# Filler matrix products on the tensor engine during the token scatter and the expert segment loop

A Trainium2 kernel in raw Bass, reviewed for correctness before it was run.

## The reference

~~~python
import numpy as np
import jax
import jax.numpy as jnp
def _softmax(x, axis=-1):
    return jax.nn.softmax(x, axis=axis)
def _gelu(x):
    return jax.nn.gelu(x, approximate=True)
def _silu(x):
    return jax.nn.silu(x)
def _sigmoid(x):
    return jax.nn.sigmoid(x)
def _layernorm(x, axis=-1, eps=1e-05):
    m = jnp.mean(x, axis=axis, keepdims=True)
    v = jnp.var(x, axis=axis, keepdims=True)
    return (x - m) / jnp.sqrt(v + eps)
def _scatter_add(tgt, idx, src, axis=0):
    return tgt.at[idx].add(src)
def _segment_sum(src, seg, n):
    return jax.ops.segment_sum(src, seg, n)
kernel_name = 'mk_gps_d1_gnn_r8_e2eb9b'
def setup_inputs(seed: int=0):
    np.random.seed(seed)
    _w = jnp.asarray
    def _rec_inputs():
        import jax
        import jax.numpy as jnp
        _gk = jax.random.key(seed)
        x = -0.0003713 + 1 * jax.random.normal(jax.random.fold_in(_gk, 1), (6250, 256), jnp.float32)
        _s = jax.random.randint(jax.random.fold_in(_gk, 2), (50000,), 0, 6250, jnp.int32)
        _d = jax.random.randint(jax.random.fold_in(_gk, 3), (50000,), 0, 6250, jnp.int32)
        _loop = jnp.arange(6250, dtype=jnp.int32)
        src = jnp.concatenate([_s, _d, _loop])
        dst = jnp.concatenate([_d, _s, _loop])
        _o = jnp.argsort(dst, stable=True)
        src = src[_o]
        dst = dst[_o]
        edge_attr_64 = 0.000189758 + 1.00013 * jax.random.normal(jax.random.fold_in(_gk, 12), (106250, 64), jnp.float32)
        return (x, src, dst, edge_attr_64)
    x, src, dst, edge_attr_64 = _rec_inputs()
    def _L0_gnn_setup():
        import jax, jax.numpy as jnp
        import numpy as np
        N_NODES = 6250
        N_EDGES = 100000
        NODE_IN = 256
        EDGE_OUT = 64
        GLOBAL_IN = 128
        NODE_OUT = 256
        HIDDEN = 512
        N_GRAPHS = 64
        key = jax.random.key(seed)
        ks = jax.random.split(key, 8)
        x = jax.random.normal(ks[0], (N_NODES, NODE_IN), dtype=jnp.float32)
        edge_index = jax.random.randint(ks[1], (2, N_EDGES), 0, N_NODES, dtype=jnp.int64)
        edge_attr = jax.random.normal(ks[2], (N_EDGES, EDGE_OUT), dtype=jnp.float32)
        u = jax.random.normal(ks[3], (N_GRAPHS, GLOBAL_IN), dtype=jnp.float32)
        batch = jnp.sort(jax.random.randint(ks[4], (N_NODES,), 0, N_GRAPHS, dtype=jnp.int64))
        in_dim = NODE_IN + EDGE_OUT + GLOBAL_IN
        b1s = 1.0 / np.sqrt(in_dim)
        b2s = 1.0 / np.sqrt(HIDDEN)
        W1 = jax.random.uniform(ks[5], (in_dim, HIDDEN), dtype=jnp.float32, minval=-b1s, maxval=b1s)
        b1 = jnp.zeros((HIDDEN,), dtype=jnp.float32)
        W2 = jax.random.uniform(ks[6], (HIDDEN, NODE_OUT), dtype=jnp.float32, minval=-b2s, maxval=b2s)
        b2 = jnp.zeros((NODE_OUT,), dtype=jnp.float32)
        return {'x': x, 'edge_index': edge_index, 'edge_attr': edge_attr, 'u': u, 'batch': batch, 'W1': W1, 'b1': b1, 'W2': W2, 'b2': b2}
    _L0_gnn_all = _L0_gnn_setup()
    _L0_gnn_in = {k: v for k, v in _L0_gnn_all.items() if k in ('u', 'W1', 'b1', 'W2', 'b2')}
    del _L0_gnn_all
    def _L0_mix_setup():
        import jax, jax.numpy as jnp
        import numpy as np
        EMB, HEADS, DEPTH, SEQ, BATCH = (256, 8, 4, 1024, 4)
        DH = EMB // HEADS
        FF = 4 * EMB
        EPS = 1e-05
        def _layernorm(x, g, b):
            mu = x.mean(-1, keepdims=True)
            var = ((x - mu) ** 2).mean(-1, keepdims=True)
            return (x - mu) * jax.lax.rsqrt(var + EPS) * g + b
        def _linear_attn(x, Wq, Wk, Wv, Wo, bo):
            b, n, dm = x.shape
            split = lambda t: t.reshape(b, n, HEADS, DH).transpose(0, 2, 1, 3)
            scale = DH ** (-0.25)
            q = jax.nn.softmax(split(x @ Wq) * scale, axis=-1)
            k = jax.nn.softmax(split(x @ Wk) * scale, axis=-2)
            v = split(x @ Wv)
            context = jnp.einsum('bhnd,bhne->bhde', k, v)
            out = jnp.einsum('bhnd,bhde->bhne', q, context)
            out = out.transpose(0, 2, 1, 3).reshape(b, n, dm)
            return out @ Wo + bo
        def _forward(x, Wq, Wk, Wv, Wo, bo, ln1_g, ln1_b, W1, b1, W2, b2, ln2_g, ln2_b):
            for i in range(DEPTH):
                h = _layernorm(x, ln1_g[i], ln1_b[i])
                x = x + _linear_attn(h, Wq[i], Wk[i], Wv[i], Wo[i], bo[i])
                h = _layernorm(x, ln2_g[i], ln2_b[i])
                x = x + (jax.nn.gelu(h @ W1[i] + b1[i], approximate=False) @ W2[i] + b2[i])
            return x
        key = jax.random.key(seed)
        ks = jax.random.split(key, 8)
        w = lambda k, shape: jax.random.normal(k, shape, dtype=jnp.float32) * 0.02
        D = DEPTH
        return {'x': jax.random.normal(ks[0], (BATCH, SEQ, EMB), dtype=jnp.float32), 'Wq': w(ks[1], (D, EMB, EMB)), 'Wk': w(ks[2], (D, EMB, EMB)), 'Wv': w(ks[3], (D, EMB, EMB)), 'Wo': w(ks[4], (D, EMB, EMB)), 'bo': jnp.zeros((D, EMB), jnp.float32), 'ln1_g': jnp.ones((D, EMB), jnp.float32), 'ln1_b': jnp.zeros((D, EMB), jnp.float32), 'W1': w(ks[5], (D, EMB, FF)), 'b1': jnp.zeros((D, FF), jnp.float32), 'W2': w(ks[6], (D, FF, EMB)), 'b2': jnp.zeros((D, EMB), jnp.float32), 'ln2_g': jnp.ones((D, EMB), jnp.float32), 'ln2_b': jnp.zeros((D, EMB), jnp.float32)}
    _L0_mix_all = _L0_mix_setup()
    _L0_mix_in = {k: v for k, v in _L0_mix_all.items() if k in ('Wq', 'Wk', 'Wv', 'Wo', 'bo', 'ln1_g', 'ln1_b', 'W1', 'b1', 'W2', 'b2', 'ln2_g', 'ln2_b')}
    del _L0_mix_all
    def _L0_ffn_setup():
        import jax, jax.numpy as jnp
        import numpy as np
        B, K, D = (512, 16, 256)
        E = 32
        H = int(D * 0.25)
        key = jax.random.key(seed)
        ks = jax.random.split(key, 7)
        d_rs = D ** (-0.5)
        h_rs = H ** (-0.5)
        x = jax.random.normal(ks[0], (B, K, D), dtype=jnp.float32)
        router_w = jax.random.uniform(ks[1], (E, D), jnp.float32, -d_rs, d_rs)
        router_b = jax.random.uniform(ks[2], (E,), jnp.float32, -d_rs, d_rs)
        W1 = jax.random.uniform(ks[3], (E, D, H), jnp.float32, -h_rs, h_rs)
        b1 = jax.random.uniform(ks[4], (E, H), jnp.float32, -h_rs, h_rs)
        W2 = jax.random.uniform(ks[5], (E, H, D), jnp.float32, -d_rs, d_rs)
        b2 = jax.random.uniform(ks[6], (E, D), jnp.float32, -d_rs, d_rs)
        return {'x': x, 'router_w': router_w, 'router_b': router_b, 'W1': W1, 'b1': b1, 'W2': W2, 'b2': b2}
    _L0_ffn_all = _L0_ffn_setup()
    _L0_ffn_in = {k: v for k, v in _L0_ffn_all.items() if k in ('router_w', 'router_b', 'W1', 'b1', 'W2', 'b2')}
    del _L0_ffn_all
    return {'x': x, 'src': src, 'dst': dst, 'edge_attr_64': edge_attr_64, 'L0_gnn_u': _L0_gnn_in['u'], 'L0_gnn_W1': _L0_gnn_in['W1'], 'L0_gnn_b1': _L0_gnn_in['b1'], 'L0_gnn_W2': _L0_gnn_in['W2'], 'L0_gnn_b2': _L0_gnn_in['b2'], 'L0_mix_Wq': _L0_mix_in['Wq'], 'L0_mix_Wk': _L0_mix_in['Wk'], 'L0_mix_Wv': _L0_mix_in['Wv'], 'L0_mix_Wo': _L0_mix_in['Wo'], 'L0_mix_bo': _L0_mix_in['bo'], 'L0_mix_ln1_g': _L0_mix_in['ln1_g'], 'L0_mix_ln1_b': _L0_mix_in['ln1_b'], 'L0_mix_W1': _L0_mix_in['W1'], 'L0_mix_b1': _L0_mix_in['b1'], 'L0_mix_W2': _L0_mix_in['W2'], 'L0_mix_b2': _L0_mix_in['b2'], 'L0_mix_ln2_g': _L0_mix_in['ln2_g'], 'L0_mix_ln2_b': _L0_mix_in['ln2_b'], 'L0_ffn_router_w': _L0_ffn_in['router_w'], 'L0_ffn_router_b': _L0_ffn_in['router_b'], 'L0_ffn_W1': _L0_ffn_in['W1'], 'L0_ffn_b1': _L0_ffn_in['b1'], 'L0_ffn_W2': _L0_ffn_in['W2'], 'L0_ffn_b2': _L0_ffn_in['b2']}
def reference(x, src, dst, edge_attr_64, L0_gnn_u, L0_gnn_W1, L0_gnn_b1, L0_gnn_W2, L0_gnn_b2, L0_mix_Wq, L0_mix_Wk, L0_mix_Wv, L0_mix_Wo, L0_mix_bo, L0_mix_ln1_g, L0_mix_ln1_b, L0_mix_W1, L0_mix_b1, L0_mix_W2, L0_mix_b2, L0_mix_ln2_g, L0_mix_ln2_b, L0_ffn_router_w, L0_ffn_router_b, L0_ffn_W1, L0_ffn_b1, L0_ffn_W2, L0_ffn_b2):
    import jax
    import jax.numpy as jnp
    def _L0_gnn_ref(x, edge_index, edge_attr, u, batch, W1, b1, W2, b2):
        import jax, jax.numpy as jnp
        import numpy as np
        N_NODES = 6250
        N_EDGES = 100000
        NODE_IN = 256
        EDGE_OUT = 64
        GLOBAL_IN = 128
        NODE_OUT = 256
        HIDDEN = 512
        N_GRAPHS = 64
        n = x.shape[0]
        src = edge_index[0]
        sums = jax.ops.segment_sum(edge_attr, src, num_segments=n)
        counts = jax.ops.segment_sum(jnp.ones((edge_attr.shape[0],), edge_attr.dtype), src, num_segments=n)
        edge_attr_agg = sums / jnp.maximum(counts, 1.0)[:, None]
        u_expanded = u[batch]
        combined = jnp.concatenate([x, edge_attr_agg, u_expanded], axis=1)
        h = jax.nn.relu(combined @ W1 + b1)
        return h @ W2 + b2
    def _L0_mix_ref(x, Wq, Wk, Wv, Wo, bo, ln1_g, ln1_b, W1, b1, W2, b2, ln2_g, ln2_b):
        import jax, jax.numpy as jnp
        import numpy as np
        EMB, HEADS, DEPTH, SEQ, BATCH = (256, 8, 4, 1024, 4)
        DH = EMB // HEADS
        FF = 4 * EMB
        EPS = 1e-05
        def _layernorm(x, g, b):
            mu = x.mean(-1, keepdims=True)
            var = ((x - mu) ** 2).mean(-1, keepdims=True)
            return (x - mu) * jax.lax.rsqrt(var + EPS) * g + b
        def _linear_attn(x, Wq, Wk, Wv, Wo, bo):
            b, n, dm = x.shape
            split = lambda t: t.reshape(b, n, HEADS, DH).transpose(0, 2, 1, 3)
            scale = DH ** (-0.25)
            q = jax.nn.softmax(split(x @ Wq) * scale, axis=-1)
            k = jax.nn.softmax(split(x @ Wk) * scale, axis=-2)
            v = split(x @ Wv)
            context = jnp.einsum('bhnd,bhne->bhde', k, v)
            out = jnp.einsum('bhnd,bhde->bhne', q, context)
            out = out.transpose(0, 2, 1, 3).reshape(b, n, dm)
            return out @ Wo + bo
        def _forward(x, Wq, Wk, Wv, Wo, bo, ln1_g, ln1_b, W1, b1, W2, b2, ln2_g, ln2_b):
            for i in range(DEPTH):
                h = _layernorm(x, ln1_g[i], ln1_b[i])
                x = x + _linear_attn(h, Wq[i], Wk[i], Wv[i], Wo[i], bo[i])
                h = _layernorm(x, ln2_g[i], ln2_b[i])
                x = x + (jax.nn.gelu(h @ W1[i] + b1[i], approximate=False) @ W2[i] + b2[i])
            return x
        return _forward(x, Wq, Wk, Wv, Wo, bo, ln1_g, ln1_b, W1, b1, W2, b2, ln2_g, ln2_b)
    def _L0_ffn_ref(x, router_w, router_b, W1, b1, W2, b2):
        import jax, jax.numpy as jnp
        import numpy as np
        B, K, D = (512, 16, 256)
        E = 32
        H = int(D * 0.25)
        xf = x.reshape(-1, D)
        logits = xf @ router_w.T + router_b
        idx = jnp.argmax(logits, axis=-1)
        w1t = jnp.take(W1, idx, axis=0)
        h = jnp.einsum('nd,ndh->nh', xf, w1t) + jnp.take(b1, idx, axis=0)
        h = jax.nn.relu(h)
        w2t = jnp.take(W2, idx, axis=0)
        out = jnp.einsum('nh,nhd->nd', h, w2t) + jnp.take(b2, idx, axis=0)
        out = jax.nn.relu(out)
        return out.reshape(x.shape)
    edge_index = jnp.stack([src, dst])
    batch0 = jnp.zeros((6250,), jnp.int32)
    xn = _layernorm(x, axis=-1)
    x = x + _L0_gnn_ref(xn, edge_index, edge_attr_64, L0_gnn_u, batch0, L0_gnn_W1, L0_gnn_b1, L0_gnn_W2, L0_gnn_b2) + _L0_mix_ref(xn[None], L0_mix_Wq, L0_mix_Wk, L0_mix_Wv, L0_mix_Wo, L0_mix_bo, L0_mix_ln1_g, L0_mix_ln1_b, L0_mix_W1, L0_mix_b1, L0_mix_W2, L0_mix_b2, L0_mix_ln2_g, L0_mix_ln2_b)[0]
    x = x + _L0_ffn_ref(_layernorm(x, axis=-1)[None], L0_ffn_router_w, L0_ffn_router_b, L0_ffn_W1, L0_ffn_b1, L0_ffn_W2, L0_ffn_b2)[0]
    return x
_drawn_inputs = setup_inputs
def setup_inputs(seed=0):
    import zlib
    import numpy as np
    out = dict(_drawn_inputs(seed))
    spreads = {'L0_gnn_b1': (0.0, 0.309),
     'L0_gnn_b2': (0.0, 0.1),
     'L0_mix_bo': (0.0, 0.1),
     'L0_mix_ln1_g': (1.0, 0.6),
     'L0_mix_ln1_b': (0.0, 0.529),
     'L0_mix_b1': (0.0, 0.1),
     'L0_mix_b2': (0.0, 0.1),
     'L0_mix_ln2_g': (1.0, 0.582),
     'L0_mix_ln2_b': (0.0, 0.457)}
    factors = {'edge_attr_64': 3.968,
     'L0_mix_Wq': 31.351,
     'L0_mix_Wk': 31.097,
     'L0_ffn_b1': 8.0,
     'L0_ffn_b2': 4.688}
    for name, (base, spread) in spreads.items():
        noise = np.random.default_rng([zlib.crc32(name.encode()), seed]).standard_normal(out[name].shape)
        drawn = base * np.exp(spread * noise) if base else spread * noise
        out[name] = jnp.asarray(drawn.astype(out[name].dtype))
    for name, factor in factors.items():
        out[name] = (out[name] * factor).astype(out[name].dtype)
    return out
~~~

## The kernel before

This version passed the check below.

Parts that the change does not touch are left out, as marked.

~~~python
from contextlib import ExitStack
import concourse.bass as bass
from concourse import mybir
F32 = mybir.dt.float32
F32R = mybir.dt.float32r
I32 = mybir.dt.int32
U16 = mybir.dt.uint16
BF16 = mybir.dt.bfloat16
U32 = mybir.dt.uint32
ALU = mybir.AluOpType
ACT = mybir.ActivationFunctionType
AX = mybir.AxisListType.X
P = 125
TILES = 50
D = 256
KC = D // 128
PAIR = 2
GROUPS = TILES // PAIR
LAST = GROUPS - 1
GT = PAIR * P
N = P * TILES
LAYERS = 4
HEADS = 8
DH = D // HEADS
FF = 4 * D
FC = FF // 128
EA = 64
EDGES = 106250
ECOL = EDGES // P
ROW = EA + 1
SEG = 1024
SEGR = SEG // 128
ETILES = -(-EDGES // SEG)
ESEGS = ETILES + TILES - 1
CH = 17
CHUNKS = ECOL // CH
GH = 512
GHC = GH // 128
GLOB = 128
EXP = 32
EXP_PART = 4
EH = 64
YROW = D + 4
FSEGS = TILES + EXP - 1
RIN = 6
SEG_STEP = 6
YIN = 9
OUTS = 3
LOADED_GAP = 9472
EPS = 1e-5
RSQRT_MAGIC = float(0x5f3759df)
RND = 8388608.0
ROWS_LN = LAYERS * KC
NROW = 4 * ROWS_LN + LAYERS * FC + GHC + 1
NCONST = 10 + 128 // DH
SCALE = DH ** -0.25
SORT_AT = (2, 15)
SPARE = ETILES * SEG - EDGES
SPARE_P = SPARE // 2
XPIECE = 25
BLOCK_FIRST = (0, 4, 8, 12, 16, 20, 23)
BLOCK_LAST = (3, 7, 11, 15, 19, 22, 24)
BLOCKS = len(BLOCK_FIRST)
BLOCK_OF = [sum(g >= f for f in BLOCK_FIRST) - 1 for g in range(GROUPS)]
MAX_AT = {BLOCK_LAST[b] + 2: b for b in range(BLOCKS - 1)}
WEIGH_AT = {**{6 + g: [g] for g in range(16)}, 22: [16, 17], 23: [18], 24: [19]}
SUM_AT = {10: 0, 14: 1, 18: 2, 22: 3}
XR = 7
KR = 5
SCATTERS_DRAIN = 14
SCATTERS_STEP = {0: (6, 5), 1: (6, 6), 2: (6, 6), 3: (4, 4)}
HALF = ECOL // 2
KINDS = TILES
MASKS = 4
SELECTORS = 4
UPPER = 64
BOTH = UPPER + KINDS
COARSE = 2.0 ** 32
RANKS_EARLY = 8
TABLES_AT = 21
PLACED_AT = 22
RANKS_AT = [[RANKS_EARLY + 2 * t, RANKS_EARLY + 2 * t + 1] if RANKS_EARLY + 2 * t < KINDS else [] for t in range(GROUPS)]
def build(nc, x, src, edge_attr, u, gW1, gb1, gW2, gb2, Wq, Wk, Wv, Wo, bo, ln1_g, ln1_b, mW1, mb1, mW2, mb2,
          ln2_g, ln2_b, rw, rb, fW1, fb1, fW2, fb2, out):
    edges_sorted = nc.dram_tensor("edges_sorted", (ETILES * SEG, ROW), F32, kind="Internal").ap()
    tokens_sorted = nc.dram_tensor("tokens_sorted", (N, YROW), F32, kind="Internal").ap()
    queries = [nc.dram_tensor(f"queries{i}", (N, D), F32, kind="Internal").ap() for i in range(2)]
    x_rows = x.rearrange("(p t) d -> p t d", t=TILES)
    query_rows = [q.rearrange("(p t) d -> p t d", t=TILES) for q in queries]
    edge_rows = edge_attr.rearrange("(p c) a -> p c a", c=ECOL)
    ctx = ExitStack()
    with ctx:
        def sb(name, shape, dt=F32, where=None):
            return (where or ctx).enter_context(nc.sbuf_tensor(name, shape, dt))
        def both(name, shape, where=None):
            return [sb(f"{name}_{n}", shape, F32R, where) for n in ("hi", "lo")]
        bank = [ctx.enter_context(nc.psum_tensor(f"bank{i}", [128, 512], F32)) for i in range(8)]
        PT, PQ, PQT, PM, PH0, PH1, PY, PS = bank
        PK, PMQ, PG, PGL = PQ, PM, PS, PY
        PH = [PH0, PH1]
        SEG_BANK = [PK, PG]
        ZS_BANK, O_BANK = [PT, PQ, PQT], [PH0, PH1, PY]
        res = sb("res", [P, TILES, YROW])
        ident = sb("ident", [128, 128])
        ones = sb("ones", [128, 128])
        tri = sb("tri", [128, 128])
        cols = sb("cols", [128, NROW])
        iota_node = sb("iota_node", [128, P])
        iota_seg = sb("iota_seg", [128, ESEGS])
        iota_part = sb("iota_part", [128, 1])
        ekind = sb("ekind", [128, ESEGS])
        ekind_i = sb("ekind_i", [1, ESEGS], I32)
        efirst_i = sb("efirst_i", [1, ESEGS], I32)
        segtmp = sb("segtmp", [1, ESEGS])
        xst = sb("xst", [P, TILES, 2])
        cnt = sb("cnt", [P, TILES])
        tot = sb("tot", [P, TILES])
        totinc = sb("totinc", [P, TILES])
        base = sb("base", [P, TILES])
        kcol = sb("kcol", [BOTH, 5])
        cmp = sb("cmp", [TILES, ESEGS])
        staging = sb("staging", [128, 2, CH, ROW])
        stage = staging[0:P, :, :, :]
        staged_rows = staging[:, :, :, :].rearrange("p s c r -> p (s c r)")
        summed = ExitStack()
        agg = sb("agg", [P, TILES, 2 * EA + 2], F32, summed)
        x_in1 = sb("x_in1", [P, PAIR, D], F32, summed)
        summed.close()
        layers = ExitStack()
        xh2 = [sb(f"xh2_{i}", [P, PAIR, D], F32, layers) for i in range(XR)]
        kr = [sb(f"kr{i}", [P, PAIR, D], F32, layers) for i in range(KR)]
        ek = [sb(f"ek{i}", [P, PAIR, D], F32, layers) for i in range(2)]
        seg_place = ExitStack()
        oh = [sb(f"oh{i}", [128, SEGR, P], F32R, seg_place) for i in range(4)]
        ehl = [sb(f"ehl{i}", [128, SEGR, 2 * EA + 2], F32R, seg_place) for i in range(4)]
        rows_in = [staged_rows[:, i * SEGR * ROW:(i + 1) * SEGR * ROW].rearrange("p (r c) -> p r c", r=SEGR) for i in range(4)]
        rows_in += [sb(f"rows_in{i}", [128, SEGR, ROW], F32, seg_place) for i in range(RIN - 4)]
        kb = sb("kb", [128, 4, SEGR], F32, seg_place)
        seg_place.close()
        wqk = sb("wqk", [128, KC, 2 * D], F32, layers)
        raw_vo = sb("raw_vo", [128, 2, KC, D], F32, layers)
        bo_b = sb("bo_b", [128, D], F32, layers)
        kst = sb("kst", [P, TILES, 2], F32, layers)
        h2 = sb("h2", [128, KC, GT], F32, layers)
        qd = sb("qd", [P, PAIR, D], F32, layers)
        qn = sb("qn", [P, PAIR, D], F32, layers)
        kmax = sb("kmax", [P, PAIR, D], F32, layers)
        km = sb("km", [P, D], F32, layers)
        mbc = sb("mbc", [P, D], F32, layers)
        es = sb("es", [P, PAIR, D], F32, layers)
        blockmask = sb("blockmask", [128, 128], F32, layers)
        dg = sb("dg", [128, KC, 128], F32, layers)
        acc = sb("acc", [128, KC, D], F32, layers)
        gn = sb("gn", [128, KC, D], F32, layers)
        ct = sb("ct", [128, KC, 128], F32, layers)
        kind16 = sb("kind16", [P, ECOL], BF16, layers)
        kmask = [sb(f"kmask{i}", [P, ECOL], BF16, layers) for i in range(MASKS)]
        sorted_place = ExitStack()
        gb2_b = sb("gb2_b", [P, D], F32, sorted_place)
        sorted_place.close()
        column = sb("column", [BOTH, ECOL], BF16, layers)
        graph_place = ExitStack()
        raw_g2 = sb("raw_g2", [128, GHC, D], F32, graph_place)
        x_in0 = sb("x_in0", [P, PAIR, D], F32, graph_place)
        graph_place.close()
        x_in = [x_in0, x_in1]
        src_f = sb("src_f", [P, ECOL], F32, layers)
        pos_i = sb("pos_i", [P, ECOL], I32, layers)
        first_use = ExitStack()
        bn_x = sb("bn_x", [P, TILES, 6], F32, first_use)
        lnt_x = sb("lnt_x", [P, 8, TILES], F32, first_use)
        lnt_xi = sb("lnt_xi", [P, TILES], I32, first_use)
        scr = [sb(f"scr{i}", [P, ECOL], F32, first_use) for i in range(3)]
        src_i = sb("src_i", [P, ECOL], I32, first_use)
        first_use.close()
        w1 = both("w1", [128, KC, FF], layers)
        w2 = both("w2", [128, FC, D], layers)
        graph_raw = ExitStack()
        raw_g1 = sb("raw_g1", [128, 3, GH], F32, graph_raw)
        raw_gu = sb("raw_gu", [128, GH], F32, graph_raw)
        graph_raw.close()
        raw = sb("raw", [128, KC * FF], F32, layers)
        b2_b = sb("b2_b", [P, D], F32, layers)
        b1p = sb("b1p", [128, FC], F32, layers)
        minus_half = sb("minus_half", [P, PAIR], F32, layers)
        gelu_warm = sb("gelu_warm", [1, 2], F32, layers)
        bn1 = sb("bn1", [P, PAIR, 6], F32, layers)
        bn2 = sb("bn2", [P, PAIR, 6], F32, layers)
        mv1 = sb("mv1", [P, PAIR, 2], F32, layers)
        mv2 = sb("mv2", [P, PAIR, 2], F32, layers)
        ve1 = sb("ve1", [P, PAIR], F32, layers)
        ve2 = sb("ve2", [P, PAIR], F32, layers)
        r1 = sb("r1", [P, PAIR], F32, layers)
        r2 = sb("r2", [P, PAIR], F32, layers)
        xh1 = sb("xh1", [P, PAIR, D], F32, layers)
        h1 = both("h1", [128, KC, GT], layers)
        qT = sb("qT", [128, KC, GT], F32, layers)
        qin = sb("qin", [P, PAIR, D], F32, layers)
        hid = [sb(f"hid{i}", [128, 2, GT], F32, layers) for i in range(2)]
        hidh = [both(f"hidh{i}", [128, 2, GT], layers) for i in range(2)]
        qstat = sb("qstat", [P, 3, PAIR * HEADS], F32, layers)
        mnew = sb("mnew", [128, KC], F32, layers)
        mrun = sb("mrun", [128, 2, KC], F32, layers)
        fd = sb("fd", [128, KC], F32, layers)
        fexp_k = sb("fexp_k", [128, 2, KC], F32, layers)
        esacc = sb("esacc", [128, KC], F32, layers)
        esrec = sb("esrec", [128, KC], F32, layers)
# ... lines 208 to 271 left out
        def sems(names):
            return [ctx.enter_context(nc.semaphore(n)) for n in names.split()]
        src_loaded, rows_loaded, w_mix, w_1, w_2, w_b2 = sems("src_loaded rows_loaded w_mix w_1 w_2 w_b2")
        X_LOADED = [ctx.enter_context(nc.semaphore(f"x_loaded{i}")) for i in range(TILES // XPIECE)]
# ... lines 276 to 294 left out
        S_IN = [ctx.enter_context(nc.semaphore(f"s_in{i}")) for i in range(RIN)]
# ... lines 296 to 301 left out
        F_IN = [ctx.enter_context(nc.semaphore(f"f_in{i}")) for i in range(YIN)]
        f_bias, f_ones, f_scat, f_z = sems("f_bias f_ones f_scat f_z")
        f_T, f_zT, f_w1, f_h, f_hTs, f_o = sems("f_T f_zT f_w1 f_h f_hTs f_o")
        f_row, f_idx, f_out0, f_out1, f_out2 = sems("f_row f_idx f_out0 f_out1 f_out2")
        ATTR, SCATTERED = [attr0, attr1], [scattered0, scattered1]
        N_IN, F_OUT = [n_in0, n_in1], [f_out0, f_out1, f_out2]
        def mm(o, left, right, start, stop):
            return nc.tensor.matmul(o, left, right, start=start, stop=stop, skip_group_check=True)
        def mm3(o, left, right, start, stop):
            (lh, ll), (rh, rl) = left, right
            mm(o, lh, rh, start, False)
            mm(o, lh, rl, False, False)
            return mm(o, ll, rh, False, stop)
        def counted(eng, value):
            if isinstance(value, int):
# ... lines 317 to 325 left out
        def segments(eng, depth, body):
# ... lines 327 to 331 left out
            with eng.Fori(1, FSEGS // YIN) as q:
                for r in range(YIN):
                    step(q, r, lambda d: True)
            for r in range(depth):
                step(FSEGS // YIN, r, lambda d, r=r: d > r)
        ALL = LAYERS * GROUPS
        ALL_BLOCKS = LAYERS * BLOCKS
# ... lines 339 to 375 left out
        SCATTER = scatter_plan()
# ... lines 377 to 407 left out
        def _(sp):
# ... lines 409 to 528 left out
            for g in range(2, GROUPS):
# ... lines 530 to 532 left out
                if g % 2 == 0 and g // 2 - 1 < EXP // EXP_PART:
                    load_experts(g // 2 - 1)
            sp.wait_ge(f_scat, 16 * TILES)
            sp.wait_ge(r_table, 2)
            for n in range(FSEGS):
# ... lines 538 to 543 left out
        def _(pool):
            nc.gpsimd.memset(ones[:, :], 1.0).then_inc(consts, 1)
            nc.gpsimd.memset(blockmask[:, :], 0.0).then_inc(consts, 1)
            nc.gpsimd.memset(stage[:, 0, :, :], 0.0).then_inc(consts, 1)
# ... lines 548 to 551 left out
            pool.wait_ge(consts, 5)
            nc.gpsimd.affine_select(out=ident[:, :], in_=ones[:, :], compare_op=ALU.is_equal, fill=0.0,
                                    base=0, pattern=[[-1, 128]], channel_multiplier=1).then_inc(consts, 1)
            nc.gpsimd.affine_select(out=tri[:, :], in_=ones[:, :], compare_op=ALU.is_gt, fill=0.0,
                                    base=0, pattern=[[1, 128]], channel_multiplier=-1).then_inc(consts, 1)
            pool.wait_ge(consts, 7)
# ... lines 558 to 560 left out
            for tile, pattern, mult in ((iota_node, [[TILES, P]], 0), (iota_seg, [[1, ESEGS]], 0), (iota_part, [[1, 1]], 1)):
                nc.gpsimd.iota(tile[:, :], pattern=pattern, base=0, channel_multiplier=mult,
                               allow_small_or_imprecise_dtypes=True).then_inc(consts, 1)
            own = [0]
            def own_step(instruction):
# ... lines 566 to 637 left out
            nc.gpsimd.iota(res[:, :, D + 2], pattern=[[1, TILES]], base=0, channel_multiplier=TILES,
                           allow_small_or_imprecise_dtypes=True).then_inc(f_ones, 1)
            pool.wait_ge(f_ones, 2)
            for i in range(GROUPS + 4):
# ... lines 642 to 648 left out
            for t in range(TILES):
                nc.gpsimd.indirect_dma_start(
                    out=tokens_sorted, out_offset=bass.IndirectOffsetOnAxis(ap=fpos_i[:, t:t + 1], axis=0),
                    in_=res[:, t, :], in_offset=None).then_inc(f_scat, 16)
            pool.wait_ge(f_scat, 16 * TILES)
            for n in range(FSEGS):
                pool.wait_ge(f_row, n + 1)
# ... lines 656 to 662 left out
        def _(act):
# ... lines 664 to 666 left out
            act.wait_ge(cols_T, 1)
            nc.scalar.copy(cols[:, :], PS[:, 0:NROW]).then_inc(cols_ready, 1)
            act.wait_ge(cols_ready, 1)
            def normalise_input(g):
# ... lines 671 to 806 left out
            def drain(l):
                L = l + 1
# ... lines 809 to 837 left out
            def graph_high(g):
                act.wait_ge(n_T, g + 1)
                act.wait_ge(n_H, 2 * g)
                nc.scalar.copy(cT[0][:, 0:2, :], chunks(PT)).then_inc(n_hi, 1)
                nc.scalar.copy(cT[0][:, 2, :], PS[:, 0:GT]).then_inc(n_hi, 1)
            def graph_relu(g, c):
                act.wait_ge(n_H, 2 * g + c + 1)
# ... lines 845 to 912 left out
        def _(dve):
# ... lines 914 to 984 left out
            def first_ranks():
                one = ones[0:BOTH, 0:1].to_broadcast((BOTH, HALF))
                dve.wait_ge(sort_pe, 1)
                nc.vector.tensor_tensor_scan(first_rank[:, 0:HALF], one, PH0[0:BOTH, 0:HALF], 0.0, ALU.mult, ALU.add).then_inc(sort_dve, 1)
# ... lines 989 to 1012 left out
            nc.vector.tensor_copy(tri16[:, :], tri[:, :]).then_inc(e_mask, 1)
            nc.vector.tensor_tensor(row16[:, :], ident[0:BOTH, 0:KINDS], ident[0:BOTH, UPPER:BOTH], ALU.add).then_inc(e_mask, 1)
            step_(nc.vector.memset(count16[:, :], 0.0))
            stepped()
# ... lines 1017 to 1128 left out
            def block_max(l, b):
# ... lines 1130 to 1147 left out
                for k in range(KC):
                    a = nc.vector.tensor_scalar(dg[:, k, :], ident[:, :], now[:, k:k + 1], None, ALU.mult)
                a.then_inc(m_diag, 1)
                if b > 0:
# ... lines 1152 to 1364 left out
            def drain(l):
                L = l + 1
# ... lines 1367 to 1416 left out
            def graph_low(g):
                dve.wait_ge(n_hi, 2 * g + 2)
                nc.vector.tensor_tensor(cT[1][:, 0:2, :], chunks(PT), f32(cT[0][:, 0:2, :]), ALU.subtract).then_inc(n_lo, 1)
                nc.vector.tensor_tensor(cT[0][EA:2 * EA, 2, :], PS[EA:2 * EA, 0:GT], f32(cT[0][EA:2 * EA, 2, :]), ALU.subtract).then_inc(n_lo, 1)
            def graph_hidden_low(g, c):
                dve.wait_ge(n_hhi, 2 * g + c + 1)
# ... lines 1423 to 1511 left out
            dve.wait_ge(sort_pe, 4)
            nc.vector.tensor_copy(tot[:, 0:EXP], PS[0:P, 64:64 + EXP]).then_inc(sort_dve, 1)
            dve.wait_ge(sort_dve, SORT_AT[1] + 1)
            nc.vector.tensor_tensor_scan(totinc[:, 0:EXP], ones[0:P, 0:EXP], tot[:, 0:EXP], 0.0, ALU.mult, ALU.add).then_inc(sort_dve, 1)
            dve.wait_ge(sort_dve, SORT_AT[1] + 2)
            nc.vector.tensor_tensor(base[:, 0:EXP], totinc[:, 0:EXP], tot[:, 0:EXP], ALU.subtract).then_inc(sort_dve, 1)
            dve.wait_ge(sort_dve, SORT_AT[1] + 3)
            nc.vector.tensor_tensor(base[:, 0:EXP], base[:, 0:EXP], PS[0:P, 0:EXP], ALU.add).then_inc(sort_dve, 1)
            nc.vector.tensor_copy(kcol[0:EXP, 0:1], PS[0:EXP, 128:129]).then_inc(sort_dve, 1)
            dve.wait_ge(sort_dve, SORT_AT[1] + 4)
            stepped()
# ... lines 1523 to 1526 left out
            nc.vector.tensor_tensor(fpos_i[:, :], fpos[:, :], frank[:, :], ALU.add).then_inc(f_posi, 1)
            segment_tables(EXP, P, FSEGS, fkind, fkind_i, ffirst_i, 1, PS)
            for i in range(2):
                nc.vector.memset(hsT[i][EH:EH + 1, :], 1.0).then_inc(f_bias, 1)
# ... lines 1531 to 1551 left out
        def _(pe):
            def transposes(o, i, n, k=KC):
                for j in range(PAIR):
                    for c in range(k):
                        a = nc.tensor.transpose(o[0:128, c, j * n:(j + 1) * n], i[:, j, c * 128:(c + 1) * 128], ident[0:n, 0:n])
                return a
            pe.wait_ge(consts, NCONST)
            def count_edges(k):
                pe.wait_ge(e_mask, SELECTORS + k + 1)
                for h in range(2):
                    a = mm(PH[h][0:BOTH, 0:HALF], count16[0:P, KINDS - 1 - k:KINDS - 1 - k + BOTH],
                           kmask[k % MASKS][:, h * HALF:(h + 1) * HALF], k == 0, k == KINDS - 1)
                    if k == KINDS - 1 and h == 0:
                        a.then_inc(sort_pe, 1)
                a.then_inc(e_rank, 1)
            def edge_starts():
                pe.wait_ge(sort_dve, 5)
                mm(PY[0:BOTH, 130:131], tri[0:BOTH, 0:BOTH], kcol[:, 0:1], True, True).then_inc(sort_pe, 1)
            def edge_table():
                pe.wait_ge(sort_dve, SORT_AT[0] + 10)
                mm(PY[:, 0:ESEGS], ones[0:KINDS, :], cmp[0:KINDS, 0:ESEGS], True, True).then_inc(sort_pe, 1)
            def rank_edges(b):
                if b == 0:
                    pe.wait_ge(sort_dve, 7)
                pe.wait_ge(e_mask, SELECTORS + KINDS + b + 1)
                for h in range(2):
                    part = slice(h * HALF, (h + 1) * HALF)
                    if b:
                        pe.wait_ge(e_acc, 2 * (b - 1) + h + 1)
                    mm(PH[h][0:P, 0:HALF], tri16[0:P, 0:P], kmask[(KINDS + b) % MASKS][:, part], True, False)
                    mm(PH[h][0:P, 0:HALF], row16[:, b:b + 1].to_broadcast((BOTH, P)), column[:, part], False, True).then_inc(e_rank, 1)
            def transpose_queries(l, g):
                n = nth(l, g)
# ... lines 1585 to 1589 left out
            def attend(l, g):
# ... lines 1591 to 1596 left out
                for j in range(PAIR):
                    for k in range(KC):
                        a = mm(PMQ[0:P, j * D:(j + 1) * D], qT[:, k, j * P:(j + 1) * P], mmat[:, k, :], k == 0, k == KC - 1)
                a.then_inc(a_prod, 1)
            def attention_transpose(l, g):
# ... lines 1602 to 1643 left out
            def keys(l, g):
# ... lines 1645 to 1652 left out
                for j in range(PAIR):
                    for k in range(KC):
                        a = mm(PK[0:P, j * D:(j + 1) * D], h2[:, k, j * P:(j + 1) * P], wqk[:, k, 0:D], k == 0, k == KC - 1)
                a.then_inc(k_prod, 1)
            def queries_of(l, g):
# ... lines 1658 to 1662 left out
                for j in range(PAIR):
                    for k in range(KC):
                        a = mm(PMQ[0:P, j * D:(j + 1) * D], h2[:, k, j * P:(j + 1) * P], wqk[:, k, D:2 * D], k == 0, k == KC - 1)
                a.then_inc(s_prod, 1)
            def max_transpose(l, b):
                pe.wait_ge(m_pair, block(l, b) + 1)
                for k in range(KC):
                    a = nc.tensor.transpose(PK[:, k * P:(k + 1) * P], km[:, k * 128:(k + 1) * 128], ident[0:P, 0:P])
                a.then_inc(m_T, 1)
            def max_broadcast(l, b):
                pe.wait_ge(m_diag, block(l, b) + 1)
                mm(PK[0:P, D:2 * D], ones[:, 0:P], dg[:, :, :].rearrange("p k n -> p (k n)"), True, True).then_inc(m_bc, 1)
            def weigh(l, g):
                m, b = nth(l, g), BLOCK_OF[g]
# ... lines 1677 to 1683 left out
                for j in range(PAIR):
                    for h in range(KC):
                        a = mm(o[:, h * D:(h + 1) * D], ek[m % 2][:, j, h * 128:(h + 1) * 128], xh2[m % XR][:, j, :],
                               first_of_block(g) and j == 0 and h == 0, False)
                a.then_inc(g_prod, 1)
            def sum_transpose(l, b, after):
# ... lines 1690 to 1694 left out
                for h in range(KC):
                    for j in range(PAIR):
                        a = mm(PQT[:, 500 + 2 * h:502 + 2 * h], es[:, j, h * 128:(h + 1) * 128], ones[0:P, 0:2], j == 0, j == PAIR - 1)
                a.then_inc(g_sumT, 1)
            def up_bias(l, part):
# ... lines 1700 to 1704 left out
                for c in part:
                    for k in range(KC):
                        a = mm(PH0[:, 2 * c:2 * c + 1], raw[:, k * FF + c * 128:k * FF + (c + 1) * 128], gcol(LN2_B, l, k), k == 0, k == KC - 1)
                a.then_inc(b1_pe, 1)
            def context(l):
                pe.wait_ge(c_scaled, l + 1)
                for h in range(KC):
                    for k in range(KC):
                        a = nc.tensor.transpose(PT[:, k * D + h * 128:k * D + (h + 1) * 128], acc[:, h, k * 128:(k + 1) * 128], ident[:, :])
                a.then_inc(c_T, 1)
                up_bias(l, range(6, FC))
                pe.wait_ge(c_aff, l + 1)
                pe.wait_ge(w_mix, 80 * (l + 1))
                for h in range(KC):
                    for k in range(KC):
                        a = mm(PH1[:, h * 128:(h + 1) * 128], raw_vo[:, 0, k, h * 128:(h + 1) * 128],
                               gn[:, k, h * 128:(h + 1) * 128], k == 0, k == KC - 1)
                a.then_inc(c_vg, 1)
                transpose_queries(l, 0)
                pe.wait_ge(c_mask, l + 1)
                for h in range(KC):
                    a = mm(PY[:, h * D:(h + 1) * D], ct[:, h, :], raw_vo[:, 1, h, :], True, True)
                a.then_inc(c_out, 1)
            def segment(n):
# ... lines 1729 to 1734 left out
                for j in range(SEGR):
                    a = mm(SEG_BANK[n % 2][0:P, 0:2 * EA + 2], oh[n % 4][:, j, :], ehl[n % 4][:, j, :], j == 0, j == SEGR - 1)
                a.then_inc(s_pe, 1)
            def seg_turn(n):
# ... lines 1739 to 1765 left out
                forward = t >= 0
                attention = t + 1 < GROUPS
                segs = seg_turns(t) if l == LAYERS - 1 else ()
                if attention and t >= 1:
                    transpose_queries(l, t + 1)
                for n in segs[0:1]:
                    seg_turn(n)
                if forward:
                    up(l, t, 0)
                for n in segs[1:2]:
                    seg_turn(n)
                if forward:
                    up(l, t, 1)
                if later and t in SUM_AT:
                    sum_transpose(l + 1, SUM_AT[t], t)
                if attention:
                    attend(l, t + 1)
                if t == -1:
                    transpose_queries(l, 1)
                for n in segs[2:3]:
                    seg_turn(n)
                if forward:
                    up(l, t, 2)
                    down(l, t, 0)
                if later and t >= 1:
                    key_transpose(l + 1, t - 1)
                for n in segs[3:4]:
                    seg_turn(n)
                if forward:
                    up(l, t, 3)
                if later and t in MAX_AT:
                    max_transpose(l + 1, MAX_AT[t])
                if forward:
                    down(l, t, 1)
                for n in segs[4:5]:
                    seg_turn(n)
                if later and t in MAX_AT:
                    max_broadcast(l + 1, MAX_AT[t])
                if forward:
                    down(l, t, 2)
                if later and t >= 1:
                    keys(l + 1, t - 1)
                    queries_of(l + 1, t - 1)
                for n in segs[5:6]:
                    seg_turn(n)
                if attention:
                    attention_transpose(l, t + 1)
                if later:
                    for g in WEIGH_AT.get(t, ()):
                        weigh(l + 1, g)
                if forward:
                    down(l, t, 3)
            def drain(l):
                L = l + 1
                first, final = BLOCK_FIRST[-2:]
                sum_transpose(L, BLOCKS - 3, LAST)
                up_bias(L, range(4))
                if l >= 0:
                    key_transpose(L, LAST)
                up_bias(L, range(4, 6))
                keys(L, LAST)
                weigh(L, first)
                max_transpose(L, BLOCKS - 1)
                weigh(L, first + 1)
                max_broadcast(L, BLOCKS - 1)
                weigh(L, first + 2)
                sum_transpose(L, BLOCKS - 2, LAST)
                weigh(L, final)
                weigh(L, final + 1)
                sum_transpose(L, BLOCKS - 1, LAST)
                queries_of(L, LAST)
                context(L)
            for k in range(KINDS):
                count_edges(k)
            edge_starts()
            for b in range(RANKS_EARLY):
                rank_edges(b)
            pe.wait_ge(rows_loaded, 7 * 16)
            nc.tensor.transpose(PS[:, 0:NROW], colrows[:, :], ident[0:NROW, 0:NROW]).then_inc(cols_T, 1)
            passes(step, drain)
            for n in range(SEG_STEP * GROUPS, ESEGS + 2):
                seg_turn(n)
            def graph_transpose(g):
                pe.wait_ge(n_xn, g + 1)
                pe.wait_ge(n_an, g + 1)
                pe.wait_ge(n_lo, 2 * g)
                transposes(chunks(PT), xn, P)
                for j in range(PAIR):
                    a = nc.tensor.transpose(PS[:, j * P:(j + 1) * P], an[:, j, :], ident[0:P, 0:P])
                a.then_inc(n_T, 1)
            def graph_up(g, c):
                pe.wait_ge(n_lo, 2 * g + 2)
                if g == 0:
                    pe.wait_ge(gw_lo, 2)
                    pe.wait_ge(gcol_ready, 1)
                else:
                    pe.wait_ge(n_relu, 2 * (g - 1) + c + 1)
                for m in range(2):
                    hc = slice((2 * c + m) * 128, (2 * c + m + 1) * 128)
                    for k in range(KC):
                        mm3(chunks(PH[c])[:, m, :], at(g1, slice(None), k, hc), at(cT, slice(None), k, slice(None)), k == 0, False)
                    for half in range(2):
                        a = mm(chunks(PH[c])[:, m, :], g1[half][:, 2, hc], cT[0][:, 2, :], False, half == 1)
                a.then_inc(n_H, 1)
            def graph_down(g, c):
                if g == 0:
                    pe.wait_ge(gw_lo, 3)
                if c == 0:
                    pe.wait_ge(n_y, g)
                pe.wait_ge(n_hlo, 2 * g + c + 1)
                for m in range(2):
                    for j in range(PAIR):
                        a = mm3(PY[0:P, j * D:(j + 1) * D], at(ghh[c], slice(None), m, slice(j * P, (j + 1) * P)),
                                at(g2, slice(None), 2 * c + m, slice(None)), c == 0 and m == 0 and j == 0, c == 1 and m == 1)
                a.then_inc(n_Y, 1)
            def route_transpose(g):
                pe.wait_ge(n_z, g + 1)
                pe.wait_ge(n_zTs, g)
                pe.wait_ge(rw_ready, 2)
                transposes(chunks(PQ), zt, P).then_inc(n_zT, 1)
            def route_logits(g):
                pe.wait_ge(n_zTs, g + 1)
                pe.wait_ge(n_top, g)
                for j in range(PAIR):
                    for k in range(KC):
                        a = mm(PM[0:P, j * EXP:(j + 1) * EXP], zT[:, k, j * P:(j + 1) * P], rwT[:, k, :], k == 0, k == KC - 1)
                a.then_inc(n_log, 1)
            pe.wait_ge(s_add, ESEGS)
            pe.wait_ge(gw_raw, 80)
            for c in range(GHC):
                a = mm(PM[:, 2 * c:2 * c + 1], raw_gu[:, c * 128:(c + 1) * 128], cols[:, NROW - 1:NROW], True, True)
            a.then_inc(gcol_pe, 1)
            graph_transpose(0)
            pe.wait_ge(rw_raw, 48)
            for k in range(KC):
                nc.tensor.transpose(PQ[:, k * EXP:(k + 1) * EXP], rw_in[:, k * 128:(k + 1) * 128], ident[0:EXP, 0:EXP])
            nc.tensor.transpose(PQ[0:EH, KC * EXP:(KC + 1) * EXP], fb1_r, ident[0:EXP, 0:EXP]).then_inc(rw_T, 1)
            for i in range(2, GROUPS + 6):
                def live(d):
                    return 0 <= i - d < GROUPS
                if live(2):
                    graph_up(i - 2, 0)
                if live(6):
                    route_logits(i - 6)
                if live(5):
                    route_transpose(i - 5)
                if live(2):
                    graph_up(i - 2, 1)
                if live(1):
                    graph_transpose(i - 1)
                if live(3):
                    graph_down(i - 3, 0)
                    graph_down(i - 3, 1)
            pe.wait_ge(r_cnt, 1)
            mm(PS[0:P, 0:EXP], tri[0:P, 0:P], cnt[:, 0:EXP], True, True)
            mm(PS[0:P, 64:64 + EXP], ones[0:P, 0:P], cnt[:, 0:EXP], True, True)
            mm(PS[0:EXP, 128:130], cnt[:, 0:EXP], ones[0:P, 0:2], True, True).then_inc(sort_pe, 1)
            pe.wait_ge(sort_dve, SORT_AT[1] + 5)
            mm(PS[0:EXP, 130:131], tri[0:EXP, 0:EXP], kcol[0:EXP, 0:1], True, True).then_inc(sort_pe, 1)
            pe.wait_ge(sort_dve, SORT_AT[1] + 10)
            mm(PS[:, 0:FSEGS], ones[0:EXP, :], cmp[0:EXP, 0:FSEGS], True, True).then_inc(sort_pe, 1)
            pe.wait_ge(f_w, 16 * (3 * (EXP // EXP_PART) + 1))
            pe.wait_ge(f_bias, 2)
            pe.wait_ge(rw_ready, 2)
            pe.wait_ge(r_table, 2)
            experts_of = {}
            for i in range(1, FSEGS + 3):
                if i >= 3:
                    n = i - 3
                    pe.wait_ge(f_hTs, n + 1)
                    if n >= 3:
                        pe.wait_ge(f_row, n - 2)
                    mm(O_BANK[n % 3][0:P, 0:D], hsT[n % 2][:, :], fw2[:, bass.ds(experts_of[n] * D, D)], True, True).then_inc(f_o, 1)
                if 0 <= i - 2 < FSEGS:
                    n = i - 2
                    experts_of[n] = pe.value_load(fkind_i[0:1, n:n + 1], min_val=0, max_val=EXP - 1)
                    pe.wait_ge(f_w1, n + 1)
                    pe.wait_ge(f_zT, n + 1)
                    if n >= 3:
                        pe.wait_ge(f_hTs, n - 2)
                    for k in range(KC):
                        a = mm(PM[0:EH, (n % 3) * P:(n % 3 + 1) * P], w1s[n % 3][:, k, :], zsT[n % 2][:, k, :], k == 0, k == KC - 1)
                    a.then_inc(f_h, 1)
                if i - 1 < FSEGS:
                    n = i - 1
                    pe.wait_ge(f_z, n + 1)
                    if n >= 3:
                        pe.wait_ge(f_zT, n - 2)
                    for k in range(KC):
                        a = nc.tensor.transpose(ZS_BANK[n % 3][:, k * P:(k + 1) * P], zs[n % 2][:, k * 128:(k + 1) * 128], ident[0:P, 0:P])
                    a.then_inc(f_T, 1)
    return nc
INPUTS = ["x", "src", "edge_attr_64", "L0_gnn_u", "L0_gnn_W1", "L0_gnn_b1", "L0_gnn_W2", "L0_gnn_b2", "L0_mix_Wq", "L0_mix_Wk",
          "L0_mix_Wv", "L0_mix_Wo", "L0_mix_bo", "L0_mix_ln1_g", "L0_mix_ln1_b", "L0_mix_W1", "L0_mix_b1", "L0_mix_W2",
          "L0_mix_b2", "L0_mix_ln2_g", "L0_mix_ln2_b", "L0_ffn_router_w", "L0_ffn_router_b", "L0_ffn_W1", "L0_ffn_b1",
          "L0_ffn_W2", "L0_ffn_b2"]
def kernel(**inputs):
    import numpy as np
    import concourse.bacc as bacc
    from concourse.bass_utils import run_bass_kernel_spmd
    nc = bacc.Bacc("TRN2", target_bir_lowering=False, num_devices=1)
    arrays, args = {}, []
    for name in INPUTS:
        a = np.ascontiguousarray(inputs[name])
        arrays[f"in_{name}"] = a
        args.append(nc.dram_tensor(f"in_{name}", a.shape, mybir.dt.from_np(a.dtype), kind="ExternalInput").ap())
    args.append(nc.dram_tensor("nodes_out", (N, D), F32, kind="ExternalOutput").ap())
    build(nc, *args)
    r = run_bass_kernel_spmd(nc, [arrays], core_ids=[0])
    return r.results[0]["nodes_out"]
~~~

## The change

The tensor engine has nothing to do while the 50 token scatters drain, and it has short gaps between the expert segments, so its clock can fall back to the slow rate. The change issues matrix products whose result nobody reads: five after each scatter step, paced by `f_scat`, and one per trip of the segment loop. They multiply the constants `ident` and `ones` into spare columns of the `PS` bank. The aim is to keep the array active so that the expert products run at the fast clock, with the numeric result unchanged.

~~~diff
--- before.py
+++ after.py
@@ -38,8 +38,10 @@
 GHC = GH // 128
 GLOB = 128
 EXP = 32
 EXP_PART = 4
+IDLE_SCATTER = 5
+IDLE_SEGMENT = 1
 EH = 64
 YROW = D + 4
 FSEGS = TILES + EXP - 1
 RIN = 6
@@ -1927,8 +1929,14 @@
             pe.wait_ge(f_w, 16 * (3 * (EXP // EXP_PART) + 1))
             pe.wait_ge(f_bias, 2)
             pe.wait_ge(rw_ready, 2)
             pe.wait_ge(r_table, 2)
+            def idle_product():
+                mm(PS[:, 256:256 + 128], ident[:, :], ones[:, :], True, True)
+            for t in range(1, TILES + 1):
+                pe.wait_ge(f_scat, 16 * t)
+                for _ in range(IDLE_SCATTER):
+                    idle_product()
             experts_of = {}
             for i in range(1, FSEGS + 3):
                 if i >= 3:
                     n = i - 3
@@ -1953,8 +1961,10 @@
                         pe.wait_ge(f_zT, n - 2)
                     for k in range(KC):
                         a = nc.tensor.transpose(ZS_BANK[n % 3][:, k * P:(k + 1) * P], zs[n % 2][:, k * 128:(k + 1) * 128], ident[0:P, 0:P])
                     a.then_inc(f_T, 1)
+                for _ in range(IDLE_SEGMENT):
+                    idle_product()
     return nc
 INPUTS = ["x", "src", "edge_attr_64", "L0_gnn_u", "L0_gnn_W1", "L0_gnn_b1", "L0_gnn_W2", "L0_gnn_b2", "L0_mix_Wq", "L0_mix_Wk",
           "L0_mix_Wv", "L0_mix_Wo", "L0_mix_bo", "L0_mix_ln1_g", "L0_mix_ln1_b", "L0_mix_W1", "L0_mix_b1", "L0_mix_W2",
           "L0_mix_b2", "L0_mix_ln2_g", "L0_mix_ln2_b", "L0_ffn_router_w", "L0_ffn_router_b", "L0_ffn_W1", "L0_ffn_b1",
~~~

## The check

The check is the build for the chip, then a run in the instruction-level simulator with its race detector on. The run must end, and the outputs must be finite and agree with the reference within bounds. The ways it can end:

A. it passes
B. a data race: two accesses to the same memory (SBUF, PSUM or DRAM) that nothing orders, a PSUM bank conflict among them
C. a semaphore race: a wait that different increments can meet, or an increment or clear that is not ordered with a wait and can change what the wait sees
D. deadlock or hang: instructions wait on each other for ever, whether the build finds the cycle, the simulator stops, or the run times out
E. NaN or inf turns up in an output or on the way
F. wrong values: finite, but they differ from the reference by more than the check allows
G. a read of memory that was never written or still holds another tile's data, or an access out of bounds
H. the build refuses the kernel: no space, an operand or instruction that the hardware rules do not allow, or a check of the builder such as low-precision accumulation
I. the chip stops the program with an error

## The review, before the run

**1. `f_scat`: who raises it, who waits.** This place deserves the least trust. GpSimd runs `for t in range(TILES)` with one `indirect_dma_start(...).then_inc(f_scat, 16)` per trip. The shown loop body has no wait between trips, so up to 50 scatters are in flight on one semaphore, whose final value is 16 × 50 = 800.

Before the change, the waits on `f_scat` in the shown code, on SP and GpSimd, are both `wait_ge(f_scat, 16 * TILES)`. Only the complete set of increments can meet 800, so they are unambiguous.

The change adds `pe.wait_ge(f_scat, 16 * t)` for t = 1..50. Forty-nine of these are intermediate values. The Trainium skill's DMA page says a DMA's 16 increments come from engines that finish independently, and that two DMAs in flight sharing a semaphore can fill each other's count. At t = 1 the value 16 may be all of scatter 0, or 10 increments from scatter 0 and 6 from scatter 1. No code orders scatter t+1's increments after the wait for scatter t.

The filler products read no scattered data, so numbers cannot suffer. A detector that judges semaphores rather than data still sees a wait that different increments can meet.

The rest of the kernel points the same way. Streams with several DMAs in flight have a semaphore per slot (`S_IN` with 6, `F_IN` with 9, `F_OUT` with 3, `X_LOADED` per piece, `SCATTERED` with 2). Bulk loads are awaited only at the total (`f_w` at 16 × 25, `gw_raw` at 80, `rows_loaded` at 7 × 16). The new loop is the first shown place to take partial counts from an unpaced stream. It escapes only if the detector treats scatters of one GpSimd queue as completing in order.

**2. Deadlock.** PE reaches the loop after `pe.wait_ge(r_table, 2)`. Its last product for the segment table has already been issued. The scatters need `fpos_i`, which DVE produces (`f_posi`) before `segment_tables`. The shown scatter path needs nothing further from PE. Fifty increments of 16 meet the largest wait, 800. The first transpose waited on `f_z`, whose rows SP loads only after `f_scat` reached 800, so PE is not held at any new point. Safe.

**3. The `PS` bank.** The fillers write `PS[:, 256:384]`, one bank, 128 fp32 columns. The last shown reader of `PS` is DVE's `segment_tables(..., PS)`. `r_table` 2 covers its finished tables, and PE waits for that before the first filler. In the expert phase, the transposes use PT, PQ and PQT, the hidden product uses PM, and the outputs use PH0, PH1 and PY. `PS` belongs to none of these. A start flag there clears written-bits for the bank, but no accumulation group is open in it. Safe, as far as the shown code goes.

**4. Repeated writes by PE to the same columns.** There are 50 × 5 + 83 = 333 of them, all on one engine, and the tensor-engine page says products complete in program order. Each has start and stop true. Safe.

**5. Operands.** `ident` and `ones` are fp32 [128, 128], written by GpSimd at the start and covered by `pe.wait_ge(consts, NCONST)`. No later write is shown. The output is [128, 128], within the 512-column limit. No uninitialised read.

**6. Segment loop.** Trips run over `range(1, FSEGS + 3)`, which is 83, unrolled in Python. One extra product per trip changes no semaphore count and no register from `value_load`. The slot waits on `f_hTs`, `f_zT` and `f_row` are unchanged.

**7. Numerics.** Nothing reads columns 256:384 afterwards. Values, NaN and bounds are unaffected.

The only open suspicion is the partial-count wait on `f_scat`. No line in the shown code closes it.

Chances: A 21%, B 4%, C 70%, D 2%, E 0.5%, F 0.5%, G 0.5%, H 1%, I 0.5%.

Forecast: C.

## The result

The version failed with a semaphore race.

~~~text
SemaphoreRace: PE (I-50798) waits for semaphore $240 f_scat >= 16, which can be met by Pool (I-8883) (incremented it to 16) and also by Pool (I-8928) (incremented it to 256): on hardware the wait may pass after either.
~~~

## The repair

A later version passed the same check. Against the failing version:

~~~diff
--- before.py
+++ after.py
@@ -33,19 +33,19 @@
 ETILES = -(-EDGES // SEG)
 ESEGS = ETILES + TILES - 1
 CH = 17
 CHUNKS = ECOL // CH
 GH = 512
 GHC = GH // 128
 GLOB = 128
 EXP = 32
 EXP_PART = 4
-IDLE_SCATTER = 5
+IDLE_SCATTER = 48
 IDLE_SEGMENT = 1
 EH = 64
 YROW = D + 4
 FSEGS = TILES + EXP - 1
 RIN = 6
 SEG_STEP = 6
 YIN = 9
 OUTS = 3
 LOADED_GAP = 9472
@@ -646,18 +646,20 @@
                     nc.gpsimd.tensor_tensor(pair(res, i), pair(res, i), x_in[i % 2][:, :, :], ALU.add).then_inc(n_x, 1)
                 if i >= 4:
                     pool.wait_ge(n_ve, i - 3)
                     nc.gpsimd.tensor_tensor(pair(res, i - 4, D + 1)[:, :, D], gve[:, :], tail_half[:, :], ALU.pow).then_inc(n_root, 1)
             pool.wait_ge(f_posi, 1)
             for t in range(TILES):
                 nc.gpsimd.indirect_dma_start(
                     out=tokens_sorted, out_offset=bass.IndirectOffsetOnAxis(ap=fpos_i[:, t:t + 1], axis=0),
                     in_=res[:, t, :], in_offset=None).then_inc(f_scat, 16)
+                if t == TILES - 4:
+                    nc.gpsimd.memset(tail_half[:, :], -0.5).then_inc(f_ones, 1)
             pool.wait_ge(f_scat, 16 * TILES)
             for n in range(FSEGS):
                 pool.wait_ge(f_row, n + 1)
                 pool.wait_ge(f_idx, 2 * n + 2)
                 nc.gpsimd.indirect_dma_start(
                     out=out, out_offset=bass.IndirectOffsetOnAxis(ap=oidx[n % OUTS][:, :], axis=0),
                     in_=orow[n % OUTS][:, :], in_offset=None, bounds_check=N - 1, oob_is_err=False).then_inc(F_OUT[n % OUTS], 16)
             for slot in range(OUTS):
                 pool.wait_ge(F_OUT[slot], 16 * (FSEGS // OUTS))
@@ -1926,22 +1928,21 @@
             mm(PS[0:EXP, 130:131], tri[0:EXP, 0:EXP], kcol[0:EXP, 0:1], True, True).then_inc(sort_pe, 1)
             pe.wait_ge(sort_dve, SORT_AT[1] + 10)
             mm(PS[:, 0:FSEGS], ones[0:EXP, :], cmp[0:EXP, 0:FSEGS], True, True).then_inc(sort_pe, 1)
             pe.wait_ge(f_w, 16 * (3 * (EXP // EXP_PART) + 1))
             pe.wait_ge(f_bias, 2)
             pe.wait_ge(rw_ready, 2)
             pe.wait_ge(r_table, 2)
             def idle_product():
                 mm(PS[:, 256:256 + 128], ident[:, :], ones[:, :], True, True)
-            for t in range(1, TILES + 1):
-                pe.wait_ge(f_scat, 16 * t)
-                for _ in range(IDLE_SCATTER):
-                    idle_product()
+            pe.wait_ge(f_ones, 3)
+            for _ in range(IDLE_SCATTER):
+                idle_product()
             experts_of = {}
             for i in range(1, FSEGS + 3):
                 if i >= 3:
                     n = i - 3
                     pe.wait_ge(f_hTs, n + 1)
                     if n >= 3:
                         pe.wait_ge(f_row, n - 2)
                     mm(O_BANK[n % 3][0:P, 0:D], hsT[n % 2][:, :], fw2[:, bass.ds(experts_of[n] * D, D)], True, True).then_inc(f_o, 1)
                 if 0 <= i - 2 < FSEGS:
~~~

## Which parts matter

Each of these was run through the same check:

- only the part of the repair at lines 42 to 42 (from `IDLE_SCATTER = 5`) of the failing version: failed with a semaphore race, as before
- only the part of the repair at lines 655 to 655 (from `pool.wait_ge(f_scat, 16 * TILES)`) of the failing version: failed with a semaphore race, as before
- only the part of the repair at lines 1935 to 1938 (from `for t in range(1, TILES + 1):`) of the failing version: deadlocked ("DeadlockException: Deadlock detected! / simulate(): machine quiescent with 36 timeline(s) still parked — deadlock: /   core 0 I-15604: parked on SemWait { wait: SyncWait { sync_type: semaphore, id: 242, ant_name: Some("f_T"), wait_mode: sem_ge_imm, wait_value: Some(1), wait_reg: None }, receive_overhead_ns: 8 }")
- the repair without its part at lines 42 to 42 (from `IDLE_SCATTER = 5`) of the failing version: passed the check
- the repair without its part at lines 655 to 655 (from `pool.wait_ge(f_scat, 16 * TILES)`) of the failing version: deadlocked ("DeadlockException: Deadlock detected! / simulate(): machine quiescent with 43 timeline(s) still parked — deadlock: /   core 0 I-15604: parked on SemWait { wait: SyncWait { sync_type: semaphore, id: 242, ant_name: Some("f_T"), wait_mode: sem_ge_imm, wait_value: Some(1), wait_reg: None }, receive_overhead_ns: 8 }")
- the repair without its part at lines 1935 to 1938 (from `for t in range(1, TILES + 1):`) of the failing version: failed with a semaphore race, as before

## Why

The fault is the wait added inside the new filler loop:

`for t in range(1, TILES + 1):`
`    pe.wait_ge(f_scat, 16 * t)`

`f_scat` is raised by GpSimd, once for each of the 50 token scatters, through `.then_inc(f_scat, 16)`. That loop has no wait between one scatter and the next, so many scatters can be in flight on the one semaphore. Before the change, the printed waits on `f_scat` all asked for `16 * TILES`, which is 800. Only the complete set of increments meets 800. The new loop adds waits at 16, 32 and so on up to 784, and each of those 49 is a partial count.

The message is about the first of them, `f_scat >= 16`. It names a scatter that brought the count to 16 and another that brought it to 256. At 16 per scatter, 256 is 16 × 16, so these are the first and the sixteenth scatters in the simulator's count. Nothing in the printed code makes the sixteenth wait for PE to have passed its first wait, and nothing there orders it behind the first scatter's completion. The wait therefore does not identify the scatter it appears to name.

The repair has three parts, and the runs of parts separate them.

- Without this part the race stays as before.
- A marker is added: GpSimd issues `nc.gpsimd.memset(tail_half[:, :], -0.5).then_inc(f_ones, 1)` when `t == TILES - 4`, after 47 scatters have been issued and before the last three. This supplies the third increment of `f_ones`.
- `IDLE_SCATTER` goes from 5 to 48. The repair without it passed, and on its own it leaves the race. It only sets the length of the burst.

The first two parts must come together. With the new wait and no marker, the run deadlocks. In code order PE stands at `pe.wait_ge(f_ones, 3)`, ahead of the segment loop and its first `a.then_inc(f_T, 1)`. The instruction the tool prints is parked on `f_T` for value 1. It waits for PE, and PE waits for an increment of `f_ones` that no printed code issues. That PE is parked there is read from the code, because the printed line shows only the `f_T` waiter.

This is a cure and not a silencing. The new wait can be met by one increment only, from an engine instruction. It means that GpSimd has reached that place in its program, not that any scatter has landed. That is enough, because the fillers read only `ident` and `ones`. The readers of the scattered rows still wait for 800. The price is pacing: 250 fillers spread over the scatters become 48 in one burst.

The evidence does not settle why the tool names the sixteenth scatter and not the second. Nor does it settle whether the rule objects to unordered DMA completions or to any unpaced producer of this kind. A single `pe.wait_ge(f_scat, 16 * TILES)` in place of the loop's waits should also remove the ambiguity, but the fillers would then run after the scatters; not run.

## On a chip

The ambiguity is real on a chip: by the Trainium skill's DMA page, DMAs in flight on one semaphore can fill each other's count, so 16 need not mean that the first scatter has landed. Here it should do no harm to the results, since by the printed code the fillers read only constants, write `PS` columns that no printed line reads afterwards, and the users of the scattered rows wait for the full 800. Only the moment at which the fillers run would change; no chip run is shown.

## The review in hindsight

The review was right, in letter and in cause. The deciding step was to set the new `pe.wait_ge(f_scat, 16 * t)` against the scatter loop and see that "The shown loop body has no wait between trips". It then compared the 49 partial counts with the older waits at `16 * TILES`, which only the full set can meet.

It also separated harmless data from an ambiguous semaphore: "The filler products read no scattered data, so numbers cannot suffer", yet the wait can still be met by different increments. The repair, which moves the wait and touches no data path of the scatters, fits that.

It left one way out, that the detector might treat scatters of one GpSimd queue as completing in order. The failure shows that the wait did not escape that way. The review's example mixed scatters 0 and 1, while the tool named counts of 16 and 256, which is the same kind of ambiguity over a longer reach. No real flaw shows.

## What to carry to other kernels

When a change adds a wait on a DMA semaphore, check whether it asks for the final total or for a partial count, and whether anything holds back the next DMA on that semaphore. Partial counts of an unpaced stream are ambiguous even when the waiting code reads none of the data. If only pacing is wanted, an increment on an instruction of the issuing engine can serve as a marker, as it did in the version that passed. Add the wait and its increment together, because the wait alone deadlocked here.
